# A change to a kernel

A Trainium2 kernel in Tile for eight cores. Each change is traced through the code before it is run; then its result is given, and at the end why.

## The inputs

From the reference program:

~~~python
kernel_name = 'mk_cond_seq_d1_seqx_r2_88543b'
~~~

The reference program's inputs, by name, type and shape, before any split over the cores:

~~~text
x: bfloat16 [4, 1024, 512]
cond_1024: bfloat16 [4, 512]
L0_cond_ln_g: bfloat16 [512]
L0_cond_ln_b: bfloat16 [512]
L0_cond_Wg: bfloat16 [512, 512]
L0_cond_bg: bfloat16 [512]
L0_cond_Wb: bfloat16 [512, 512]
L0_cond_bb: bfloat16 [512]
L0_cond_Wqkv: bfloat16 [1536, 512]
L0_cond_bqkv: bfloat16 [1536]
L0_cond_Wp: bfloat16 [512, 512]
L0_cond_bp: bfloat16 [512]
L0_cond_W1: bfloat16 [2048, 512]
L0_cond_b1: bfloat16 [2048]
L0_cond_W2: bfloat16 [512, 2048]
L0_cond_b2: bfloat16 [512]
~~~

## The kernel

This version passes the check below.

~~~python
import concourse.bass as bass
import concourse.tile as tile
from concourse import mybir
from concourse.libnrt import (
    PhysicalAddress,
    get_dma_mask_from_physical,
    logical_to_physical_core_id,
)
from concourse.masks import make_identity
BF = mybir.dt.bfloat16
F32 = mybir.dt.float32
ACTF = mybir.ActivationFunctionType
ALU = mybir.AluOpType
POOL = mybir.EngineType.Pool
SP = mybir.EngineType.SP
PE = mybir.EngineType.PE
ACT = mybir.EngineType.Activation
DVE = mybir.EngineType.DVE
EPS = 1e-5
SHIFT = 56.0
LOW, HIGH = 1e-36, 1e32
SECTIONS = [(0, 3, g) for g in range(3)] + [(t, 1, 3) for t in range(3)] + [(3, 1, g) for g in range(4)]
INV = 1.0 / 512.0 ** 0.5
def input_shard_spec():
    return {
        "x": (("core_a", "core_b"), "hbm", None),
        "cond_1024": (("core_a", "core_b"), None),
    }
def _peer(arm, rank):
    lg = arm.logical - arm.logical % 8 + rank
    phys = logical_to_physical_core_id(lg, arm.node_id_4)
    pa = PhysicalAddress.from_phys(phys, node_id=arm.node_id_4)
    mask = get_dma_mask_from_physical(arm.pa.phys, phys)
    return pa.pnc, pa.rid, mask
def kernel(tc, ins, outs):
    nc = tc.nc
    with (
        tc.sbuf_pool(name="const", bufs=1) as cp,
        tc.sbuf_pool(name="pbuf", bufs=8) as pp,
        tc.sbuf_pool(name="work", bufs=2) as wp,
        tc.psum_pool(name="ps_s", bufs=1) as ps_s,
        tc.psum_pool(name="ps_o", bufs=1) as ps_o,
        tc.psum_pool(name="ps_m", bufs=1) as ps_m,
    ):
        k = _Kernel()
        k.tc, k.nc, k.ins, k.out = tc, nc, ins, outs[0]
        k.cp, k.pp, k.wp, k.ps_s, k.ps_o, k.ps_m = cp, pp, wp, ps_s, ps_o, ps_m
        k.KV = [[cp.tile([128, 512 + 4 * 132], BF, name=f"kv{s}{g}") for g in range(4)] for s in range(2)]
        k.rx = [cp.tile([128, 7, 512], BF, name=f"rx{t}") for t in range(3)]
        k.rx3 = [cp.tile([128, 7, 256], BF, name=f"rx3{t}") for t in range(2)]
        k.flags = cp.tile([128, 8, 1], F32, name="flags")
        k.rxf = nc.dram_tensor("rxf", [7, 128, 4, 512], BF)
        k.yf = cp.tile([128, 4, 512], BF, name="yf")
        k.y = [cp.tile([128, 512], BF, name=f"y{t}") for t in range(3)]
        k.y3 = [cp.tile([128, 256], BF, name=f"y3{t}") for t in range(2)]
        with tc.collective(
            replica_groups=[list(range(8))],
            shared_outs=[t[:] for t in k.KV[1] + k.rx + k.rx3 + [k.flags]] + [k.rxf[:, :, :, :]],
            sems=11,
        ) as cc:
            k.cc = cc
            with tc.manual_schedule(engines={PE, ACT, DVE, POOL}):
                k.held, k.used = set(), [0, 1]
                k.head()
                k.main()
                k.guard()
class _Kernel:
    def W(self, n):
        return self.ins["L0_cond_" + n]
    def head(self):
        tc, nc, cp, wp = self.tc, self.nc, self.cp, self.wp
        W = self.W
        x, cond = self.ins["x"], self.ins["cond_1024"]
        wg = cp.tile([128, 4, 512], BF, name="wg")
        wb = cp.tile([128, 4, 512], BF, name="wb")
        wp_n = self.wp_n = cp.tile([128, 4, 512], BF, name="wp_n")
        wq_n = self.wq_n = cp.tile([128, 4, 3, 512], BF, name="wq_n")
        xs = self.xs = cp.tile([128, 4, 512], BF, name="xs")
        condb = cp.tile([128, 512], BF, name="condb")
        vecs = cp.tile([4, 4 * 128 + 384], BF, name="vecs")
        bpb = self.bpb = cp.tile([128, 512], BF, name="bpb")
        xr = x[0, :, :].rearrange("(t p) d -> p t d", p=128)
        wqr = W("Wqkv")[:, :].rearrange("(t p c) d -> p t c d", t=4, c=3)
        nat = lambda n: W(n)[:, :].rearrange("(t p) d -> p t d", p=128)
        v4 = lambda n: W(n)[:].rearrange("(t p) -> t p", t=4)
        epst = cp.tile([128, 1], F32, name="epst")
        nc.vector.memset(epst[:], EPS)
        warm = cp.tile([128, 1], F32, name="warm")
        nc.scalar.activation(warm[:], epst[:], ACTF.Exp)
        nc.scalar.dma_start(out=condb[:], in_=cond[0:1, :].partition_broadcast(128))
        for i, n in enumerate(("ln_g", "bg", "ln_b", "bb")):
            nc.scalar.dma_start(out=vecs[:, i * 128:(i + 1) * 128], in_=v4(n))
        for t0, t1 in ((0, 1), (1, 2), (2, 4)):
            nc.sync.dma_start(out=xs[:, t0:t1, :], in_=xr[:, t0:t1, :])
        nc.sync.dma_start(out=wg[:], in_=nat("Wg"))
        nc.sync.dma_start(out=wq_n[:, 0, 0:2, :], in_=wqr[:, 0, 0:2, :])
        nc.sync.dma_start(out=vecs[:, 512:896], in_=v4("bqkv"))
        nc.sync.dma_start(out=wb[:], in_=nat("Wb"))
        nc.sync.dma_start(out=wq_n[:, 0, 2, :], in_=wqr[:, 0, 2, :])
        for g in range(1, 4):
            nc.sync.dma_start(out=wq_n[:, g, :, :], in_=wqr[:, g, :, :])
        nc.sync.dma_start(out=wp_n[:], in_=nat("Wp"))
        nc.sync.dma_start(out=bpb[:], in_=W("bp")[:].rearrange("(o d) -> o d", o=1).partition_broadcast(128))
        zer = self.zer = cp.tile([128, 512], BF, name="zer")
        nc.vector.memset(zer[:], 0.0)
        ident = self.ident = cp.tile([128, 128], BF, name="ident")
        make_identity(nc, ident[:])
        ident4 = ident[0:4, 0:4]
        ones1 = self.ones1 = cp.tile([1, 128], BF, name="ones1")
        nc.vector.memset(ones1[:], 1.0)
        for g in range(4):
            vv = self.KV[0][g][:, 512:].rearrange("p (t h e) -> p t h e", t=4, h=4)
            nc.vector.memset(vv[:, :, :, 32:33], 1.0)
        nhalf = self.nhalf = cp.tile([128, 4], F32, name="nhalf")
        nc.vector.memset(nhalf[:], -0.5)
        wT = self.wT = [[cp.tile([128, 4, 128], BF, name=f"wT{g}{c}") for c in range(3)] for g in range(4)]
        hT = self.hT = [cp.tile([128, 512], BF, name=f"hT{k}") for k in range(4)]
        self.qT = [cp.tile([128, 512], BF, name=f"qT{g}") for g in range(4)]
        self.qb = [cp.tile([128, 1], F32, name=f"qb{g}") for g in range(4)]
        self.vb = [cp.tile([128, 1], F32, name=f"vb{g}") for g in range(4)]
        gam = cp.tile([128, 4], F32, name="gam")
        ga = cp.tile([128, 4], F32, name="ga")
        ba = self.ba = cp.tile([128, 4], F32, name="ba")
        A = self.A = cp.tile([128, 4], F32, name="A")
        C = self.C = cp.tile([128, 4], F32, name="C")
        Cb = self.Cb = cp.tile([128, 4], BF, name="Cb")
        mv = cp.tile([128, 4, 2], F32, name="mv")
        ve = cp.tile([128, 4], F32, name="ve")
        rstd = cp.tile([128, 4], F32, name="rstd")
        xh = [cp.tile([128, 512], BF, name=f"xh{t}") for t in range(4)]
        gm = self.gm = [cp.tile([128, 512], BF, name=f"gm{t}") for t in range(4)]
        nmr = cp.tile([128, 2], F32, name="nmr")
        vT = cp.tile([128, 28], F32, name="vT")
        lng, bg, lnb, bb = (vT[:, i * 4:(i + 1) * 4] for i in range(4))
        self.bq, self.bv = vT[:, 16:20], vT[:, 24:28]
        def accum(src, dst):
            jk = wp.tile([128, 512], BF, name="jk", tag="jk")
            nc.scalar.activation(jk[:], src, ACTF.Copy, accum_out=dst)
        st = [wp.tile([128, 6], F32, name=f"st{t}") for t in range(4)]
        for p in (0, 2):
            for t in (p, p + 1):
                nc.vector.bn_stats(out=st[t][:], in_=xs[:, t, :])
            if p:
                nc.vector.scalar_tensor_tensor(out=nmr[:], in0=mv[:, 0:2, 0], scalar=-1.0, in1=rstd[:, 0:2],
                                               op0=ALU.mult, op1=ALU.mult)
            for t in (p, p + 1):
                nc.vector.bn_aggr(out=mv[:, t, :], in_=st[t][:])
            nc.vector.tensor_scalar(out=ve[:, p:p + 2], in0=mv[:, p:p + 2, 1], scalar1=EPS, scalar2=None, op0=ALU.add)
            nc.gpsimd.tensor_tensor(out=rstd[:, p:p + 2], in0=ve[:, p:p + 2], in1=nhalf[:, 0:2], op=ALU.pow)
        def dot(src, dst):
            jv = wp.tile([128, 512], BF, name="jv", tag="jv")
            nc.vector.scalar_tensor_tensor(out=jv[:], in0=src, scalar=1.0, in1=condb[:],
                                           op0=ALU.mult, op1=ALU.mult, accum_out=dst)
        for t in (0, 1):
            nc.scalar.activation(xh[t][:], xs[:, t, :], ACTF.Identity, scale=rstd[:, t:t + 1], bias=nmr[:, t:t + 1])
        for t in (1, 2):
            nc.vector.tensor_mul(out=gm[t][:], in0=wg[:, t, :], in1=condb[:])
            accum(gm[t][:], ga[:, t:t + 1])
        dot(wg[:, 3, :], ga[:, 3:4])
        for t in (2, 3):
            nc.vector.tensor_scalar(out=xh[t][:], in0=xs[:, t, :], scalar1=mv[:, t, 0:1],
                                    scalar2=rstd[:, t:t + 1], op0=ALU.subtract, op1=ALU.mult)
        dot(wg[:, 0, :], ga[:, 0:1])
        self.busy(14)
        th = [self.ps_s.tile([128, 3 - i, 1024], BF, name=f"th{i}", tag=f"s{3 - i}") for i in range(2)]
        vps = self.ps_o.tile([128, 512], BF, name="vps", tag="o")
        bq3 = vecs[:, 512:896].rearrange("t (p c) -> t p c", c=3)
        def xT(t):
            for k in range(4):
                nc.tensor.transpose(th[k % 2][:, k // 2, t * 128:(t + 1) * 128],
                                    xh[t][:, k * 128:(k + 1) * 128], ident[:])
        xT(0)
        xT(1)
        tw, _ = self.mtile([128, 2, 4, 128], BF)
        for c in (0, 1):
            for k in range(4):
                nc.tensor.transpose(tw[:, c, k, :], wq_n[:, 0, c, k * 128:(k + 1) * 128], ident[:])
        for i in range(4):
            nc.tensor.transpose(vps[:, i * 4:(i + 1) * 4], vecs[:, i * 128:(i + 1) * 128], ident4)
        for c in range(3):
            nc.tensor.transpose(vps[:, 16 + c * 4:20 + c * 4], bq3[:, :, c], ident4)
        xT(2)
        xT(3)
        nc.vector.tensor_copy(out=vT[:], in_=vps[:, 0:28])
        for c in (0, 1):
            nc.scalar.activation(wT[0][c][:], tw[:, c, :, :], ACTF.Copy)
        nc.vector.tensor_add(out=gam[:], in0=ga[:], in1=bg)
        nc.vector.tensor_mul(out=A[:], in0=gam[:], in1=lng)
        qw, _ = self.mtile([128, 512], F32)
        for k in range(4):
            nc.tensor.matmul(qw[:], lhsT=wT[0][0][:, k, :], rhs=wb[:, k, :], start=(k == 0), stop=(k == 3))
        hsrc = lambda k: th[k % 2][:, k // 2, 0:512]
        for k in (0, 2, 3):
            nc.vector.tensor_scalar(out=hT[k][:], in0=hsrc(k), scalar1=A[:, k:k + 1], scalar2=None, op0=ALU.mult)
        nc.scalar.activation(hT[1][:], hsrc(1), ACTF.Copy, scale=A[:, 1:2])
        for t in range(4):
            nc.gpsimd.tensor_mul(out=gm[t][:], in0=wb[:, t, :], in1=condb[:])
        pj = [self.ps_s.tile([128, 3 - i, 512], F32, name=f"pj{i}", tag=f"s{3 - i}")[:, 0, :] for i in range(2)]
        for k in (0, 1, 2, 3):
            nc.tensor.matmul(pj[0], lhsT=wT[0][1][:, k, :], rhs=hT[k][:], start=(k == 0), stop=(k == 3))
        for k in (0, 1, 2, 3):
            nc.tensor.matmul(pj[1], lhsT=wT[0][0][:, k, :], rhs=hT[k][:], start=(k == 0), stop=(k == 3))
        t1 = self.t1 = cp.tile([128, 4], F32, name="t1")
        t1b = cp.tile([128, 4], BF, name="t1b")
        qd = cp.tile([128, 1], F32, name="qd")
        jq = wp.tile([128, 512], BF, name="jv", tag="jv")
        nc.vector.tensor_mul(out=t1[:], in0=gam[:], in1=lnb)
        nc.vector.tensor_add(out=t1[:], in0=t1[:], in1=bb)
        nc.vector.tensor_copy(out=t1b[:], in_=t1[:])
        nc.vector.scalar_tensor_tensor(out=jq[:], in0=qw[:], scalar=1.0, in1=condb[:],
                                       op0=ALU.mult, op1=ALU.mult, accum_out=qd[:])
        nc.vector.tensor_add(out=qd[:], in0=qd[:], in1=self.bq[:, 0:1])
        qv = self.mtile([128, 512], F32)[0]
        for k in range(4):
            nc.tensor.matmul(qv[:, 0:1], lhsT=wT[0][0][:, k, :], rhs=t1b[:, k:k + 1], start=(k == 0), stop=(k == 3))
        tv = self.ps_o.tile([128, 4, 128], BF, name="tv", tag="o")
        for k in range(4):
            nc.tensor.transpose(tv[:, k, :], wq_n[:, 0, 2, k * 128:(k + 1) * 128], ident[:])
        nc.vector.tensor_add(out=self.qb[0][:], in0=qv[:, 0:1], in1=qd[:])
        nc.scalar.activation(self.KV[0][0][:, 0:512], pj[0], ACTF.Copy)
        nc.scalar.activation(wT[0][2][:], tv[:], ACTF.Copy)
        nc.vector.tensor_scalar(out=self.qT[0][:, 0:256], in0=pj[1][:, 0:256], scalar1=self.qb[0][:], scalar2=None,
                                op0=ALU.add)
        nc.scalar.activation(self.qT[0][:, 256:512], pj[1][:, 256:512], ACTF.Identity, bias=self.qb[0][:])
        self.v0 = self.proj_pieces(0, 2)
        for f in self.v0[:2]:
            f()
    def beta(self):
        nc, cp = self.nc, self.cp
        A, C = self.A, self.C
        for t in range(4):
            jv = self.wp.tile([128, 512], BF, name="jv", tag="jv")
            nc.vector.tensor_scalar(out=jv[:], in0=self.gm[t][:], scalar1=1.0, scalar2=0.0, op0=ALU.mult, op1=ALU.add,
                                    accum_out=self.ba[:, t:t + 1])
        nc.vector.tensor_add(out=self.Cb[:], in0=self.ba[:], in1=self.t1[:])
        nc.vector.tensor_add(out=C[:], in0=self.ba[:], in1=self.t1[:])
        scr = nc.dram_tensor("ac_scr", [2, 512], F32)
        self.Abc = cp.tile([128, 512], F32, name="Abc")
        self.Cbc = cp.tile([128, 512], F32, name="Cbc")
        for i, (v, dst) in enumerate(((A, self.Abc), (C, self.Cbc))):
            nc.sync.dma_start(out=scr[i, :].rearrange("(k p) -> p k", p=128), in_=v[:])
            nc.sync.dma_start(out=dst[:], in_=scr[i:i + 1, :].partition_broadcast(128))
    def mtile(self, shape, dtype, hold=False):
        b = min((b for b in range(2) if b not in self.held), key=lambda b: self.used[b])
        if hold:
            self.held.add(b)
        self.touch(b)
        return self.ps_m.tile(shape, dtype, name=f"m{b}", tag=f"m{b}"), b
    def touch(self, b):
        self.used[b] = max(self.used) + 1
    def busy(self, n):
        for _ in range(n):
            w, _ = self.mtile([128, 512], F32)
            self.nc.tensor.matmul(w[:], lhsT=self.zer[:, 0:128], rhs=self.zer[:], start=True, stop=True,
                                  skip_group_check=True)
    def bias_mm(self, g, b, which=(0, 2)):
        nc = self.nc
        for i in which:
            for k in range(4):
                nc.tensor.matmul(b[:, i:i + 1], lhsT=self.wT[g][i][:, k, :], rhs=self.Cb[:, k:k + 1],
                                 start=(i == which[0] and k == 0), stop=(k == 3), skip_group_check=True)
        if 0 in which:
            nc.vector.tensor_add(out=self.qb[g][:], in0=b[:, 0:1], in1=self.bq[:, g:g + 1])
        if 2 in which:
            nc.vector.tensor_scalar(out=self.vb[g][:], in0=b[:, 2:3], scalar1=self.bv[:, g:g + 1], scalar2=INV,
                                    op0=ALU.add, op1=ALU.mult)
    def send_kv(self, g):
        cc = self.cc
        for arm in self.tc.SwitchCoreId([POOL]):
            pid, rid, mask = _peer(arm, (arm.logical % 8) ^ 1)
            cc.remote_dma(self.KV[1][g][:], self.KV[0][g][:], remote_sem=cc.sems[g], pid=pid, routing_id=rid,
                          dma_engine_mask=mask)
        cc.wait_inc(cc.sems[g], 16, acquire=[self.KV[1][g][:]])
    def wT_piece(self, g, c):
        nc = self.nc
        m, _ = self.mtile([128, 4, 128], BF)
        for k in range(4):
            nc.tensor.transpose(m[:, k, :], self.wq_n[:, g, c, k * 128:(k + 1) * 128], self.ident[:])
        nc.vector.tensor_copy(out=self.wT[g][c][:], in_=m[:])
    def wpT_piece(self, c):
        nc = self.nc
        m, _ = self.mtile([128, 512], BF)
        for d in range(4):
            nc.tensor.transpose(m[:, d * 128:(d + 1) * 128], self.wp_n[:, d, c * 128:(c + 1) * 128], self.ident[:])
        nc.vector.tensor_copy(out=self.wpT[:, c, :], in_=m[:])
    def bias_piece(self, g, which=(0, 2)):
        self.bias_mm(g, self.mtile([128, 256], F32)[0], which)
    def proj_pieces(self, g, c):
        nc, st = self.nc, {}
        def piece(j):
            if j == 0:
                st["m"], st["b"] = self.mtile([128, 512], F32, hold=True)
            m = st["m"]
            self.touch(st["b"])
            if j == 3:
                self.held.remove(st["b"])
            if c < 2:
                nc.tensor.matmul(m[:], lhsT=self.wT[g][c][:, j, :], rhs=self.hT[j][:], start=(j == 0), stop=(j == 3))
            else:
                for k in range(4):
                    nc.tensor.matmul(m[:, j * 128:(j + 1) * 128], lhsT=self.hT[k][:, j * 128:(j + 1) * 128],
                                     rhs=self.wT[g][2][:, k, :], start=(j == 0 and k == 0), stop=(k == 3),
                                     skip_group_check=True)
            if j == 3:
                if c == 0:
                    nc.vector.tensor_scalar(out=self.qT[g][:], in0=m[:], scalar1=self.qb[g][:],
                                            scalar2=None, op0=ALU.add)
                elif c == 1:
                    nc.vector.tensor_copy(out=self.KV[0][g][:, 0:512], in_=m[:])
                else:
                    vv = self.KV[0][g][:, 512:].rearrange("p (t h e) -> p t h e", t=4, h=4)
                    nc.vector.tensor_copy(out=vv[:, :, :, 0:32], in_=m[:].rearrange("p (t h e) -> p t h e", t=4, h=4))
                    self.send_kv(g)
        return [lambda j=j: piece(j) for j in range(4)]
    def oT_piece(self, g):
        nc = self.nc
        m, _ = self.mtile([128, 512], BF)
        for t in range(3):
            nc.tensor.transpose(m[:, t * 128:(t + 1) * 128], self.o_sb[:, t, g * 128:(g + 1) * 128], self.ident[:])
        nc.vector.tensor_scalar(out=self.oT[g][:], in0=m[:, 0:384], scalar1=INV, scalar2=self.vb[g][:],
                                op0=ALU.mult, op1=ALU.add)
    def out_pieces(self, t):
        nc, wp, st = self.nc, self.wp, {}
        h1 = lambda: st["h1"][:]
        def mm(c):
            if c == 0:
                st["m"], st["b"] = self.mtile([128, 512], F32, hold=True)
            self.touch(st["b"])
            if c == 3:
                self.held.remove(st["b"])
            nc.tensor.matmul(st["m"][:], lhsT=self.oTs(t, c), rhs=self.wpT[:, c, :],
                             start=(c == 0), stop=(c == 3))
            if c == 3:
                st["h1"] = wp.tile([128, 512], F32, name="h1", tag="h1")
                nc.vector.tensor_add(out=h1(), in0=st["m"][:], in1=self.xb[:, t, :])
        def stats():
            nm = ("st2", 6), ("mv2", 2), ("r2", 1), ("u", 512), ("hc", 512)
            for name, w in nm:
                st[name] = wp.tile([128, w], F32, name=name, tag=name)
            nc.vector.bn_stats(out=st["st2"][:], in_=h1())
            nc.vector.bn_aggr(out=st["mv2"][:], in_=st["st2"][:])
            nc.vector.tensor_scalar(out=st["r2"][:], in0=st["mv2"][:, 1:2], scalar1=EPS, scalar2=None, op0=ALU.add)
            nc.gpsimd.tensor_tensor(out=st["r2"][:], in0=st["r2"][:], in1=self.nhalf[:, 0:1], op=ALU.pow)
            nc.gpsimd.tensor_add(out=st["hc"][:], in0=h1(), in1=self.Cbc[:])
        def scale():
            nc.vector.scalar_tensor_tensor(out=st["u"][:], in0=h1(), scalar=st["mv2"][:, 0:1], in1=self.Abc[:],
                                           op0=ALU.subtract, op1=ALU.mult)
        def last():
            nc.vector.scalar_tensor_tensor(out=self.y[t][:], in0=st["u"][:], scalar=st["r2"][:], in1=st["hc"][:],
                                           op0=ALU.mult, op1=ALU.add)
            nc.sync.dma_start(out=self.out[0, t * 128:(t + 1) * 128, :], in_=self.y[t][:])
            self.to_rank0([(self.rx[t], self.y[t], self.cc.sems[4 + t], t, slice(0, 512))])
        return [lambda c=c: mm(c) for c in range(4)] + [stats, scale, last]
    def to_rank0(self, parts):
        nc, cc = self.nc, self.cc
        ov = self.out[:, :, :].rearrange("b (s t p) d -> p (b s) t d", s=2, t=4)
        for arm in self.tc.SwitchCoreId([POOL, SP]):
            r = arm.logical % 8
            if r:
                pid, rid, mask = _peer(arm, 0)
                for rx, y, sem, t, cols in parts:
                    cc.remote_dma(rx[:, r - 1, :], y[:], remote_sem=sem, pid=pid, routing_id=rid, dma_engine_mask=mask)
            else:
                total = sum(_peer(arm, k)[2].bit_count() for k in range(1, 8))
                for rx, y, sem, t, cols in parts:
                    cc.wait_inc(sem, total, acquire=[rx[:]])
                    nc.sync.dma_start(out=ov[:, 1:8, t, cols], in_=rx[:])
    def slots(self):
        fills = []
        for sec, (q0, nq, g) in enumerate(SECTIONS):
            cells = [(s, kt, q) for s in (0, 1) for kt in range(4) for q in range(nq)]
            for i in range(0, len(cells), 4):
                runs = []
                for s, kt, q in cells[i:i + 4]:
                    if runs and runs[-1][:2] == [s, kt]:
                        runs[-1][3] += 1
                    else:
                        runs.append([s, kt, q, 1])
                fills += [(sec, g, h, runs) for h in range(4)]
        res = []
        while fills:
            n = 3 - len(res) % 2
            res.append(fills[:n])
            fills = fills[n:]
        return res
    def qk(self, i, sl):
        nc = self.nc
        nb = 3 - i % 2
        s = self.ps_s.tile([128, nb, 512], F32, name="s", tag=f"s{nb}")
        for b, (sec, g, h, runs) in enumerate(sl):
            c0 = 0
            for src, kt, q, n in runs:
                qc = (SECTIONS[sec][0] + q) * 128
                nc.tensor.matmul(
                    s[:, b, c0:c0 + n * 128],
                    lhsT=self.KV[src][g][32 * h:32 * h + 32, kt * 128:(kt + 1) * 128],
                    rhs=self.qT[g][32 * h:32 * h + 32, qc:qc + n * 128],
                    start=True, stop=True, tile_position=(32 * h, 0), skip_group_check=True)
                c0 += n * 128
        p = self.pp.tile([128, 3, 512], BF, name="p", tag="p")
        n = len(sl)
        nc.scalar.activation(p[:, 0:n, :], s[:, 0:n, :], ACTF.Exp, bias=-SHIFT)
        return [(f, p, b) for b, f in enumerate(sl)]
    def pv(self, f, p, b):
        nc = self.nc
        sec, g, h, runs = f
        cells = 32 * SECTIONS[sec][1]
        if sec not in self.left:
            self.left[sec] = cells
            self.o = self.ps_o.tile([128, 512], F32, name="o", tag="o")
        j = 0
        for src, kt, q, n in runs:
            vv = self.KV[src][g][:, 512:].rearrange("p (t h e) -> p t h e", t=4, h=4)[:, kt, h, :]
            for qq in range(q, q + n):
                c0 = qq * 132 + h * 33
                nc.tensor.matmul(self.o[:, c0:c0 + 33], lhsT=p[:, b, j * 128:(j + 1) * 128], rhs=vv,
                                 start=(self.left[sec] == cells), stop=(self.left[sec] == 1),
                                 skip_group_check=True)
                self.left[sec] -= 1
                j += 1
        if self.left[sec] == 0:
            self.normalize(*SECTIONS[sec])
            return True
        return False
    def normalize(self, q0, nq, g):
        nc, wp = self.nc, self.wp
        oc = wp.tile([128, 3, 4, 33], F32, name="oc", tag="oc")
        rc = self.rc[:, q0:q0 + nq, g, :, :]
        osb = self.o_sb[:, q0:q0 + nq, g * 128:(g + 1) * 128].rearrange("p q (h e) -> p q h e", h=4)
        ov = self.o[:, 0:nq * 132].rearrange("p (q h e) -> p q h e", q=nq, h=4)
        if nq > 1:
            nc.vector.tensor_copy(out=oc[:, 0:nq], in_=ov)
            nc.vector.reciprocal(out=rc, in_=oc[:, 0:nq, :, 32:33])
            nc.gpsimd.tensor_mul(out=osb, in0=oc[:, 0:nq, :, 0:32], in1=rc.to_broadcast([128, nq, 4, 32]))
        else:
            nc.vector.reciprocal(out=rc, in_=ov[:, :, :, 32:33])
            nc.vector.tensor_mul(out=osb, in0=ov[:, :, :, 0:32], in1=rc.to_broadcast([128, nq, 4, 32]))
    def main(self):
        nc, cp = self.nc, self.cp
        self.left = {}
        self.o_sb = cp.tile([128, 4, 512], BF, name="o_sb")
        self.oT = [cp.tile([128, 384], BF, name=f"oT{g}") for g in range(3)]
        self.oT1 = {(t, g): cp.tile([128, 128], BF, name=f"oT{t}{g}")
                    for t, g in [(0, 3), (1, 3), (2, 3), (3, 0), (3, 1), (3, 2), (3, 3)]}
        self.rc = cp.tile([128, 4, 4, 4, 1], F32, name="rc")
        self.wpT = cp.tile([128, 4, 512], BF, name="wpT")
        self.xb = cp.tile([128, 3, 512], F32, name="xb")
        slots = self.slots()
        n = len(slots)
        chain, single = [], []
        put = lambda i, f: single.append((i, f))
        run = []
        chain += [(0, f) for f in self.v0[2:]]
        run += [self.beta]
        run += [lambda c=c: self.wT_piece(1, c) for c in (1, 0, 2)]
        run += [lambda: self.bias_piece(0, (2,)), lambda: self.bias_piece(1)]
        nv = len(run)
        for g in (1, 2, 3):
            for c in (1, 0, 2):
                a = self.proj_pieces(g, c)
                if c == 1 and g > 1:
                    a.insert(1, lambda g=g: self.bias_piece(g))
                if g < 3:
                    a.insert(-2, lambda g=g, c=c: self.wT_piece(g + 1, c))
                else:
                    a.insert(-2, lambda c=c: self.wpT_piece(c))
                run += a
        for i, f in enumerate(run):
            chain.append((1 if i < nv else 2 + (i - nv) * 26 // (len(run) - nv), f))
        chain.append((29, lambda: self.wpT_piece(3)))
        for i in (28, 30, 31, 32, 33, 34, 37, 40, 41, 44, 45, 46):
            put(i + 0.9, lambda: self.busy(1))
        for g, i in enumerate((13, 22, 32)):
            put(i, lambda g=g: self.oT_piece(g))
        def xb(t):
            nc.gpsimd.tensor_add(out=self.xb[:, t, :], in0=self.xs[:, t, :], in1=self.bpb[:])
        for t in range(3):
            put(16 + 3 * t, lambda t=t: xb(t))
        put(30, self.tail_rows)
        for t, i in enumerate((34, 37, 41)):
            put(i, lambda t=t: self.tr1(t, 3))
            pc = self.out_pieces(t)
            chain += [(i + 1 + j // 2, pc[j]) for j in range(4)]
            for j in range(3):
                put(i + 2.5 + j, pc[4 + j])
        put(45, lambda: self.tr1(3, 0))
        put(47, lambda: self.tr1(3, 1))
        b = self.base_pieces()
        for j, i in zip((0, 1, 2, 4, 5, 6, 7, 3, 8), (45, 46, 46, 48, 48, 49, 49, 50, 50)):
            chain.append((i, b[j]))
        single.sort(key=lambda e: e[0])
        queue, hold = [], None
        for i in range(n):
            new = self.qk(i, slots[i])
            if hold is not None and i > hold[1]:
                hold = None
            while queue and queue[0][3] <= i - 2:
                f, p, b, _ = queue[0]
                if hold is not None and f[0] != hold[0]:
                    break
                queue.pop(0)
                if self.pv(f, p, b):
                    hold = f[0], i + (SECTIONS[f[0]][1] == 1)
            queue += [(f, p, b, i) for f, p, b in new]
            while True:
                c, d = (bool(q) and q[0][0] <= i for q in (chain, single))
                if not c and not d:
                    break
                (single if d and (self.held or not c) else chain).pop(0)[1]()
        for _, fn in sorted(chain + single, key=lambda e: e[0]):
            fn()
        self.tail(queue)
    def tail_rows(self):
        nc, cp = self.nc, self.cp
        r = cp.tile([1, 512], F32, name="bc_r")
        self.bc_hi = cp.tile([1, 512], BF, name="bc_hi")
        self.bc_lo = cp.tile([1, 512], BF, name="bc_lo")
        nc.vector.tensor_add(out=r[:], in0=self.Cbc[0:1, :], in1=self.bpb[0:1, :])
        nc.vector.tensor_copy(out=self.bc_hi[:], in_=r[:])
        nc.vector.tensor_sub(out=self.bc_lo[:], in0=r[:], in1=self.bc_hi[:])
    def base_pieces(self):
        nc = self.nc
        self.h = {}
        def mm(j, lhsT, rhs):
            first = j not in self.h
            if first:
                self.h[j], _ = self.mtile([128, 512], F32, hold=True)
            nc.tensor.matmul(self.h[j][:], lhsT=lhsT[:], rhs=rhs, start=first, stop=False)
        res = []
        for j in range(2):
            res.append(lambda j=j: mm(j, self.ident, self.xs[:, 3, :]))
            if j == 0:
                res.append(lambda: mm(0, self.ones1, self.bpb[0:1, :]))
            else:
                res.append(lambda: mm(1, self.ones1, self.bc_hi[:]))
                res.append(lambda: mm(1, self.ones1, self.bc_lo[:]))
            for g in range(2):
                res.append(lambda j=j, g=g: mm(j, self.oT1[3, g], self.wpT[:, g, :]))
        return res
    def oTs(self, t, g):
        return self.oT[g][:, t * 128:(t + 1) * 128] if t < 3 and g < 3 else self.oT1[t, g][:]
    def tr1(self, t, g, tag=None):
        nc = self.nc
        m = self.ps_s.tile([128, 128], BF, name="t3", tag=tag) if tag else self.mtile([128, 128], BF)[0]
        nc.tensor.transpose(m[:], self.o_sb[:, t, g * 128:(g + 1) * 128], self.ident[:])
        nc.vector.tensor_scalar(out=self.oTs(t, g), in0=m[:], scalar1=INV, scalar2=self.vb[g][:],
                                op0=ALU.mult, op1=ALU.add)
    def tail(self, queue):
        nc, wp = self.nc, self.wp
        last = queue[-1][3]
        free = f"s{2 + last % 2}"
        while queue and queue[0][3] < last:
            f, p, b, _ = queue.pop(0)
            self.pv(f, p, b)
        def pr(g):
            for j in range(2):
                nc.tensor.matmul(self.h[j][:], lhsT=self.oTs(3, g), rhs=self.wpT[:, g, :], start=False, stop=(g == 3))
        self.tr1(3, 2, free)
        while queue:
            f, p, b, _ = queue.pop(0)
            self.pv(f, p, b)
        pr(2)
        self.tr1(3, 3, free)
        pr(3)
        self.flag()
        ha, hb = self.h[0], self.h[1]
        halves = [slice(0, 256), slice(256, 512)]
        st = wp.tile([128, 6], F32, name="st3")
        mv2 = wp.tile([128, 2], F32, name="mv3")
        r2 = wp.tile([128, 1], F32, name="r3")
        u = wp.tile([128, 512], F32, name="u3")
        nc.vector.bn_stats(out=st[:], in_=ha[:])
        nc.vector.bn_aggr(out=mv2[:], in_=st[:])
        nc.vector.tensor_scalar(out=r2[:], in0=mv2[:, 1:2], scalar1=EPS, scalar2=None, op0=ALU.add)
        nc.gpsimd.tensor_tensor(out=r2[:], in0=r2[:], in1=self.nhalf[:, 0:1], op=ALU.pow)
        inc = self.cc.remote_dma_broadcast_einops(self.flags[:], self.mine[:], remote_sem=self.cc.sems[9],
                                                  repeat="R p f -> S p R f")
        nc.vector.scalar_tensor_tensor(out=u[:], in0=ha[:], scalar=mv2[:, 0:1], in1=self.Abc[:],
                                       op0=ALU.subtract, op1=ALU.mult)
        for j, cs in enumerate(halves):
            nc.vector.scalar_tensor_tensor(out=self.y3[j][:], in0=u[:, cs], scalar=r2[:], in1=hb[:, cs],
                                           op0=ALU.mult, op1=ALU.add)
            nc.sync.dma_start(out=self.out[0, 384:512, cs], in_=self.y3[j][:])
        self.to_rank0([(self.rx3[j], self.y3[j], self.cc.sems[7 + j], 3, halves[j]) for j in range(2)])
        self.cc.wait_inc(self.cc.sems[9], inc, acquire=[self.flags[:]])
    def flag(self):
        nc, cp = self.nc, self.cp
        rc = self.rc[:, :, :, :, :].rearrange("p a b c o -> p (a b c o)")
        cl = cp.tile([128, 64], F32, name="cl")
        ne = cp.tile([128, 64], F32, name="ne")
        self.mine = cp.tile([128, 1], F32, name="mine")
        nc.vector.tensor_scalar(out=cl[:], in0=rc, scalar1=LOW, scalar2=HIGH, op0=ALU.max, op1=ALU.min)
        nc.vector.scalar_tensor_tensor(out=ne[:], in0=rc, scalar=1.0, in1=cl[:], op0=ALU.mult, op1=ALU.not_equal,
                                       accum_out=self.mine[:])
    def guard(self):
        tc, nc, cp = self.tc, self.nc, self.cp
        tot = cp.tile([128, 1], BF, name="tot")
        one = cp.tile([128, 1], BF, name="one")
        bad = cp.tile([1, 1], mybir.dt.int32, name="bad")
        nc.vector.memset(one[:], 1.0)
        with nc.allow_low_precision("only zero or not matters"):
            nc.vector.reduce_sum(out=tot[:], in_=self.flags[:, :, 0], axis=mybir.AxisListType.X)
        m = self.ps_o.tile([1, 1], F32, name="cnt", tag="o")
        nc.tensor.matmul(m[:], lhsT=tot[:], rhs=one[:], start=True, stop=True)
        nc.vector.tensor_copy(out=bad[:], in_=m[:])
        rv = nc.values_load(bad[:], engines=[PE, ACT, DVE, POOL, SP])
        with tc.If(rv > 0, preferred_fallthrough_block=False):
            self.fallback()
    def fallback(self):
        nc, wp = self.nc, self.wp
        for t in range(4):
            for g in range(4):
                for h in range(4):
                    self.exact_head(t, g, h)
                m = self.ps_m.tile([128, 128], BF, name="m0", tag="m0")
                nc.tensor.transpose(m[:], self.o_sb[:, t, g * 128:(g + 1) * 128], self.ident[:])
                nc.vector.tensor_scalar(out=self.oTs(t, g), in0=m[:], scalar1=INV, scalar2=self.vb[g][:],
                                        op0=ALU.mult, op1=ALU.add)
            m = self.ps_m.tile([128, 512], F32, name="m1", tag="m1")
            for g in range(4):
                nc.tensor.matmul(m[:], lhsT=self.oTs(t, g), rhs=self.wpT[:, g, :], start=(g == 0), stop=(g == 3))
            h1 = wp.tile([128, 512], F32, name="h1", tag="h1")
            hc = wp.tile([128, 512], F32, name="hc", tag="hc")
            u = wp.tile([128, 512], F32, name="u", tag="u")
            st = wp.tile([128, 6], F32, name="st2", tag="st2")
            mv = wp.tile([128, 2], F32, name="mv2", tag="mv2")
            r2 = wp.tile([128, 1], F32, name="r2", tag="r2")
            nc.vector.tensor_add(out=h1[:], in0=self.xs[:, t, :], in1=self.bpb[:])
            nc.vector.tensor_add(out=h1[:], in0=m[:], in1=h1[:])
            nc.vector.bn_stats(out=st[:], in_=h1[:])
            nc.vector.bn_aggr(out=mv[:], in_=st[:])
            nc.vector.tensor_scalar(out=r2[:], in0=mv[:, 1:2], scalar1=EPS, scalar2=None, op0=ALU.add)
            nc.gpsimd.tensor_tensor(out=r2[:], in0=r2[:], in1=self.nhalf[:, 0:1], op=ALU.pow)
            nc.vector.tensor_add(out=hc[:], in0=h1[:], in1=self.Cbc[:])
            nc.vector.scalar_tensor_tensor(out=u[:], in0=h1[:], scalar=mv[:, 0:1], in1=self.Abc[:],
                                           op0=ALU.subtract, op1=ALU.mult)
            nc.vector.scalar_tensor_tensor(out=self.yf[:, t, :], in0=u[:], scalar=r2[:], in1=hc[:],
                                           op0=ALU.mult, op1=ALU.add)
            nc.sync.dma_start(out=self.out[0, t * 128:(t + 1) * 128, :], in_=self.yf[:, t, :])
        ov = self.out[:, :, :].rearrange("b (s t p) d -> p (b s) t d", s=2, t=4)
        sem, cc = self.cc.sems[10], self.cc
        for arm in self.tc.SwitchCoreId([POOL, SP]):
            r = arm.logical % 8
            if r:
                pid, rid, mask = _peer(arm, 0)
                cc.remote_dma(self.rxf[r - 1, :, :, :], self.yf[:], remote_sem=sem, pid=pid, routing_id=rid,
                              dma_engine_mask=mask)
            else:
                total = sum(_peer(arm, k)[2].bit_count() for k in range(1, 8))
                cc.wait_inc(sem, total, acquire=[self.rxf[:, :, :, :]])
                for t in range(4):
                    nc.sync.dma_start(out=ov[:, 1:8, t, :], in_=self.rxf[:, :, t, :].rearrange("r p d -> p r d"))
    def exact_head(self, t, g, h):
        nc, wp = self.nc, self.wp
        hs = slice(32 * h, 32 * h + 32)
        s = self.ps_s.tile([128, 2, 512], F32, name="sx", tag="s3")
        for src in range(2):
            nc.tensor.matmul(s[:, src, :], lhsT=self.qT[g][hs, t * 128:(t + 1) * 128], rhs=self.KV[src][g][hs, 0:512],
                             start=True, stop=True, tile_position=(32 * h, 0))
        mx = wp.tile([128, 1], F32, name="mx", tag="mx")
        nc.vector.reduce_max(out=mx[:], in_=s[:], axis=mybir.AxisListType.XY)
        nc.vector.tensor_scalar(out=mx[:], in0=mx[:], scalar1=-1.0, scalar2=None, op0=ALU.mult)
        p = self.pp.tile([128, 3, 512], BF, name="p", tag="p")
        nc.scalar.activation(p[:, 0:2, :], s[:], ACTF.Exp, bias=mx[:])
        pt = self.ps_s.tile([128, 8, 128], BF, name="pt", tag="s2")
        for j in range(8):
            nc.tensor.transpose(pt[:, j, :], p[:, j // 4, (j % 4) * 128:(j % 4 + 1) * 128], self.ident[:])
        pT = self.pp.tile([128, 3, 512], BF, name="p", tag="p")
        nc.vector.tensor_copy(out=pT[:, 0:2, :], in_=pt[:].rearrange("p (a b) c -> p a (b c)", a=2))
        o = self.ps_o.tile([128, 33], F32, name="ox", tag="o")
        for j in range(8):
            vv = self.KV[j // 4][g][:, 512:].rearrange("p (t h e) -> p t h e", t=4, h=4)[:, j % 4, h, :]
            nc.tensor.matmul(o[:], lhsT=pT[:, j // 4, (j % 4) * 128:(j % 4 + 1) * 128], rhs=vv,
                             start=(j == 0), stop=(j == 7))
        rl = wp.tile([128, 1], F32, name="rl", tag="rl")
        nc.vector.reciprocal(out=rl[:], in_=o[:, 32:33])
        c0 = g * 128 + h * 32
        nc.vector.tensor_scalar(out=self.o_sb[:, t, c0:c0 + 32], in0=o[:, 0:32], scalar1=rl[:], scalar2=None,
                                op0=ALU.mult)
~~~

## The check

Each version is built for the chip and then run in the instruction-level simulator with its race detector on. The run must end, and the outputs must be finite and agree with the reference within bounds. A version can fail by a data race, a semaphore race, a deadlock, NaN or inf, wrong values, a read of memory that it has not written, or a refusal by the build. The simulator fills memory that was never written with NaN and refuses most reads of bytes that still belong to an earlier tile. Tile gives a tile its slot at its first write; tiles of one tag take their slots in the order in which the code first writes them, while other ready work may be reordered; a deadlock over slots is found when the kernel is built. The race detector takes semaphore waits and drains, with what follows from them, as order. Queue order serves between TensorE's matmuls and transposes, except in the row-tile case below; on another engine it does not order a compute instruction's write after an earlier compute instruction's read, whatever the distance. It also counts as data races, when nothing orders them, two engines on one PSUM bank and 32-partition quadrant, reads included; two matmuls from different row tiles of one tiling mode into one bank and quadrant; and two Pool instructions in which different Q7 cores both read or both write the same 16 partitions, the cores being counted from each operand's start partition. A wait on an engine's compute instruction covers its earlier compute instructions. Most reads of SBUF or PSUM bytes last written under another tensor's name are refused, padding included.

## Change 1, to the kernel above

~~~diff
--- before.py
+++ after.py
@@ -87,9 +87,10 @@
         nc.vector.memset(epst[:], EPS)
         warm = cp.tile([128, 1], F32, name="warm")
         nc.scalar.activation(warm[:], epst[:], ACTF.Exp)
-        nc.scalar.dma_start(out=condb[:], in_=cond[0:1, :].partition_broadcast(128))
         for i, n in enumerate(("ln_g", "bg", "ln_b", "bb")):
             nc.scalar.dma_start(out=vecs[:, i * 128:(i + 1) * 128], in_=v4(n))
+            if i == 0:
+                nc.scalar.dma_start(out=condb[:], in_=cond[0:1, :].partition_broadcast(128))
         for t0, t1 in ((0, 1), (1, 2), (2, 4)):
             nc.sync.dma_start(out=xs[:, t0:t1, :], in_=xr[:, t0:t1, :])
         nc.sync.dma_start(out=wg[:], in_=nat("Wg"))
@@ -151,77 +152,82 @@
             jv = wp.tile([128, 512], BF, name="jv", tag="jv")
             nc.vector.scalar_tensor_tensor(out=jv[:], in0=src, scalar=1.0, in1=condb[:],
                                            op0=ALU.mult, op1=ALU.mult, accum_out=dst)
+        vps = self.ps_o.tile([128, 512], BF, name="vps", tag="o")
+        bq3 = vecs[:, 512:896].rearrange("t (p c) -> t p c", c=3)
+        self.busy(14)
+        for i in range(4):
+            nc.tensor.transpose(vps[:, i * 4:(i + 1) * 4], vecs[:, i * 128:(i + 1) * 128], ident4)
         for t in (0, 1):
             nc.scalar.activation(xh[t][:], xs[:, t, :], ACTF.Identity, scale=rstd[:, t:t + 1], bias=nmr[:, t:t + 1])
         for t in (1, 2):
             nc.vector.tensor_mul(out=gm[t][:], in0=wg[:, t, :], in1=condb[:])
             accum(gm[t][:], ga[:, t:t + 1])
-        dot(wg[:, 3, :], ga[:, 3:4])
+        nc.vector.tensor_copy(out=vT[:, 0:16], in_=vps[:, 0:16])
         for t in (2, 3):
             nc.vector.tensor_scalar(out=xh[t][:], in0=xs[:, t, :], scalar1=mv[:, t, 0:1],
                                     scalar2=rstd[:, t:t + 1], op0=ALU.subtract, op1=ALU.mult)
+        dot(wg[:, 3, :], ga[:, 3:4])
         dot(wg[:, 0, :], ga[:, 0:1])
-        self.busy(14)
         th = [self.ps_s.tile([128, 3 - i, 1024], BF, name=f"th{i}", tag=f"s{3 - i}") for i in range(2)]
-        vps = self.ps_o.tile([128, 512], BF, name="vps", tag="o")
-        bq3 = vecs[:, 512:896].rearrange("t (p c) -> t p c", c=3)
+        hps = [th[0][:, 0, :], th[1][:, 0, :], th[0][:, 1, :], th[0][:, 2, :]]
         def xT(t):
             for k in range(4):
-                nc.tensor.transpose(th[k % 2][:, k // 2, t * 128:(t + 1) * 128],
-                                    xh[t][:, k * 128:(k + 1) * 128], ident[:])
+                nc.tensor.transpose(hps[k][:, t * 128:(t + 1) * 128], xh[t][:, k * 128:(k + 1) * 128], ident[:])
         xT(0)
-        xT(1)
         tw, _ = self.mtile([128, 2, 4, 128], BF)
         for c in (0, 1):
             for k in range(4):
                 nc.tensor.transpose(tw[:, c, k, :], wq_n[:, 0, c, k * 128:(k + 1) * 128], ident[:])
-        for i in range(4):
-            nc.tensor.transpose(vps[:, i * 4:(i + 1) * 4], vecs[:, i * 128:(i + 1) * 128], ident4)
+        xT(1)
+        xT(2)
+        xT(3)
         for c in range(3):
             nc.tensor.transpose(vps[:, 16 + c * 4:20 + c * 4], bq3[:, :, c], ident4)
-        xT(2)
-        xT(3)
-        nc.vector.tensor_copy(out=vT[:], in_=vps[:, 0:28])
         for c in (0, 1):
             nc.scalar.activation(wT[0][c][:], tw[:, c, :, :], ACTF.Copy)
+        nc.scalar.activation(vT[:, 16:28], vps[:, 16:28], ACTF.Copy)
         nc.vector.tensor_add(out=gam[:], in0=ga[:], in1=bg)
         nc.vector.tensor_mul(out=A[:], in0=gam[:], in1=lng)
+        t1 = self.t1 = cp.tile([128, 4], F32, name="t1")
+        t1b = cp.tile([128, 4], BF, name="t1b")
+        qd = cp.tile([128, 1], F32, name="qd")
+        nc.gpsimd.tensor_mul(out=t1[:], in0=gam[:], in1=lnb)
+        nc.gpsimd.tensor_add(out=t1[:], in0=t1[:], in1=bb)
+        nc.gpsimd.tensor_copy(out=t1b[:], in_=t1[:])
         qw, _ = self.mtile([128, 512], F32)
         for k in range(4):
             nc.tensor.matmul(qw[:], lhsT=wT[0][0][:, k, :], rhs=wb[:, k, :], start=(k == 0), stop=(k == 3))
-        hsrc = lambda k: th[k % 2][:, k // 2, 0:512]
+        tv = self.ps_o.tile([128, 4, 128], BF, name="tv", tag="o")
+        for k in range(4):
+            nc.tensor.transpose(tv[:, k, :], wq_n[:, 0, 2, k * 128:(k + 1) * 128], ident[:])
         for k in (0, 2, 3):
-            nc.vector.tensor_scalar(out=hT[k][:], in0=hsrc(k), scalar1=A[:, k:k + 1], scalar2=None, op0=ALU.mult)
-        nc.scalar.activation(hT[1][:], hsrc(1), ACTF.Copy, scale=A[:, 1:2])
+            nc.vector.tensor_scalar(out=hT[k][:], in0=hps[k][:, 0:512], scalar1=A[:, k:k + 1], scalar2=None,
+                                    op0=ALU.mult)
+        nc.scalar.activation(hT[1][:], hps[1][:, 0:512], ACTF.Copy, scale=A[:, 1:2])
+        nc.scalar.activation(wT[0][2][:], tv[:], ACTF.Copy)
         for t in range(4):
             nc.gpsimd.tensor_mul(out=gm[t][:], in0=wb[:, t, :], in1=condb[:])
-        pj = [self.ps_s.tile([128, 3 - i, 512], F32, name=f"pj{i}", tag=f"s{3 - i}")[:, 0, :] for i in range(2)]
+        pk = self.ps_s.tile([128, 3, 512], F32, name="pk", tag="s3")[:, 0, :]
         for k in (0, 1, 2, 3):
-            nc.tensor.matmul(pj[0], lhsT=wT[0][1][:, k, :], rhs=hT[k][:], start=(k == 0), stop=(k == 3))
-        for k in (0, 1, 2, 3):
-            nc.tensor.matmul(pj[1], lhsT=wT[0][0][:, k, :], rhs=hT[k][:], start=(k == 0), stop=(k == 3))
-        t1 = self.t1 = cp.tile([128, 4], F32, name="t1")
-        t1b = cp.tile([128, 4], BF, name="t1b")
-        qd = cp.tile([128, 1], F32, name="qd")
+            nc.tensor.matmul(pk, lhsT=wT[0][1][:, k, :], rhs=hT[k][:], start=(k == 0), stop=(k == 3))
         jq = wp.tile([128, 512], BF, name="jv", tag="jv")
-        nc.vector.tensor_mul(out=t1[:], in0=gam[:], in1=lnb)
-        nc.vector.tensor_add(out=t1[:], in0=t1[:], in1=bb)
-        nc.vector.tensor_copy(out=t1b[:], in_=t1[:])
         nc.vector.scalar_tensor_tensor(out=jq[:], in0=qw[:], scalar=1.0, in1=condb[:],
                                        op0=ALU.mult, op1=ALU.mult, accum_out=qd[:])
         nc.vector.tensor_add(out=qd[:], in0=qd[:], in1=self.bq[:, 0:1])
+        pq = self.ps_s.tile([128, 2, 512], F32, name="pq", tag="s2")[:, 0, :]
         qv = self.mtile([128, 512], F32)[0]
         for k in range(4):
-            nc.tensor.matmul(qv[:, 0:1], lhsT=wT[0][0][:, k, :], rhs=t1b[:, k:k + 1], start=(k == 0), stop=(k == 3))
-        tv = self.ps_o.tile([128, 4, 128], BF, name="tv", tag="o")
+            nc.tensor.matmul(qv[:, 256:257], lhsT=wT[0][0][:, k, :], rhs=t1b[:, k:k + 1], start=(k == 0), stop=(k == 3))
         for k in range(4):
-            nc.tensor.transpose(tv[:, k, :], wq_n[:, 0, 2, k * 128:(k + 1) * 128], ident[:])
-        nc.vector.tensor_add(out=self.qb[0][:], in0=qv[:, 0:1], in1=qd[:])
-        nc.scalar.activation(self.KV[0][0][:, 0:512], pj[0], ACTF.Copy)
-        nc.scalar.activation(wT[0][2][:], tv[:], ACTF.Copy)
-        nc.vector.tensor_scalar(out=self.qT[0][:, 0:256], in0=pj[1][:, 0:256], scalar1=self.qb[0][:], scalar2=None,
+            nc.tensor.matmul(pq[:, 0:256], lhsT=wT[0][0][:, k, :], rhs=hT[k][:, 0:256], start=(k == 0), stop=(k == 3))
+        nc.vector.tensor_add(out=self.qb[0][:], in0=qv[:, 256:257], in1=qd[:])
+        pr = self.mtile([128, 256], F32)[0]
+        for k in range(4):
+            nc.tensor.matmul(pr[:], lhsT=wT[0][0][:, k, :], rhs=hT[k][:, 256:512], start=(k == 0), stop=(k == 3))
+        nc.scalar.activation(self.KV[0][0][:, 0:512], pk, ACTF.Copy)
+        nc.vector.tensor_scalar(out=self.qT[0][:, 0:256], in0=pq[:, 0:256], scalar1=self.qb[0][:], scalar2=None,
                                 op0=ALU.add)
-        nc.scalar.activation(self.qT[0][:, 256:512], pj[1][:, 256:512], ACTF.Identity, bias=self.qb[0][:])
+        nc.scalar.activation(self.qT[0][:, 256:512], pr[:], ACTF.Identity, bias=self.qb[0][:])
         self.v0 = self.proj_pieces(0, 2)
         for f in self.v0[:2]:
             f()
@@ -451,17 +457,19 @@
         put = lambda i, f: single.append((i, f))
         run = []
         chain += [(0, f) for f in self.v0[2:]]
-        run += [self.beta]
-        run += [lambda c=c: self.wT_piece(1, c) for c in (1, 0, 2)]
-        run += [lambda: self.bias_piece(0, (2,)), lambda: self.bias_piece(1)]
-        nv = len(run)
+        run += [lambda: self.wT_piece(1, 1)]
+        nv = 1
         for g in (1, 2, 3):
             for c in (1, 0, 2):
                 a = self.proj_pieces(g, c)
                 if c == 1 and g > 1:
                     a.insert(1, lambda g=g: self.bias_piece(g))
+                if g == 1 and c == 1:
+                    a.insert(2, lambda: self.wT_piece(1, 0))
+                    a += [self.beta, lambda: self.wT_piece(1, 2), lambda: self.bias_piece(0, (2,)),
+                          lambda: self.bias_piece(1)]
                 if g < 3:
-                    a.insert(-2, lambda g=g, c=c: self.wT_piece(g + 1, c))
+                    a.insert(-2 if g > 1 or c != 1 else 3, lambda g=g, c=c: self.wT_piece(g + 1, c))
                 else:
                     a.insert(-2, lambda c=c: self.wpT_piece(c))
                 run += a
~~~

### Trace

1. The hunks, in diff order.
 - DMA hunk: the `condb` load moves behind the `ln_g` load, on the ACT queue.
 - Head hunk, transposes: `vps` (tag `o`) and `busy(14)` move up. `vT` is filled in two parts, columns 0:16 by DVE and 16:28 by ACT. `dot(wg[:, 3, :])` moves after the `xh` writes. `hps` remaps the four `th` banks, and `xT` is reordered around `tw`.
 - Head hunk, arithmetic: `t1`, `t1b` move to Pool, and `tv` moves earlier. `pj` becomes `pk` (tag `s3`) and `pq` (tag `s2`), with a new `pr` from `mtile`. `qv` uses column 256.
 - `main` hunk: `run` starts with one `wT_piece(1, 1)` and `nv = 1`. `beta`, the other `wT_piece(1, ·)` calls and the bias pieces go into the list for g=1, c=1.

2. `condb` load. Its readers `dot`, `tensor_mul`, `jq` all follow in code and depend on the tile, so the later position on the queue only delays them. Closed.

3. `vps` in two parts. PE writes 0:16, DVE reads 0:16 with `vT[:, 0:16]`, PE then writes 16:28, and ACT reads 16:28. Could the PE write meet the DVE read in the one bank? Tile orders accesses of two engines to one bank within a tensor. Is there a cycle? The first four transposes need only `vecs`, `ident` and the busy matmuls. The DVE copy needs them and the DVE work written before it. The second group needs the DVE copy and `vecs[:, 512:896]`. None of these waits on a later instruction. The outputs are unit-step bf16 with four columns on 4-byte boundaries, which meets the whole-word rule for 2-byte transposes in the Trainium skill's PSUM page. Closed.

4. `hps`. k=0 is `th[0]` bank 0, k=1 is `th[1]` bank 0, and k=2 and 3 are `th[0]` banks 1 and 2. `th[0]` has three banks of 1024 bf16 (2 KiB each), so the indices fit. `xT(0..3)` fills columns 0:512 of each, and the readers use `hps[k][:, 0:512]`. All are written before being read. Closed.

5. Pool arithmetic. `t1`, `t1b`, `gam`, `lnb` and `bb` are all SBUF, legal for Pool, and start at partition 0, so each core rereads its own 16 partitions. `gam` needs all of `ga`: columns 1 and 2 come from `accum`, 3 and 0 from `dot`. `bg`, `lng`, `lnb` and `bb` lie in `vT[:, 0:16]`, written by DVE. `self.bq` lies in 16:20, written by ACT. Closed.

6. PSUM slots in head. `used` starts at [0, 1]; fourteen busy tiles alternate m0, m1. Then `tw` is m0, `qw` m1, `qv` m0, `pr` m1, and `v0` holds m0.
 - `qw` waits for `wT[0][0]`.
 - `tv` needs `vps` released by the ACT copy of 16:28, which precedes `hT[1]` on ACT.
 - `qv` needs `tw` read by the two ACT copies.
 - `pr` needs `qw` read by `jq`, which precedes the `qb` add on DVE.
 - `v0` needs `qv` read by the `qb` add.
 - `pk` needs `th[0]` read by three DVE ops, and `pq` needs `th[1]` read by ACT.

 Every wait points to earlier code, so there is no cycle. `qv[:, 256:257]` is inside its 512 columns. Closed.

7. Order inside `run` for g=1. The list for c=1 starts as p0..p3. `insert(2, ...)` gives p0, p1, wT10, p2, p3. The `+=` adds beta, wT12, bias0, bias1. `insert(3, ...)` puts wT21 after wT10. The result is p0, p1, wT10, wT21, p2, p3, beta, wT12, bias0, bias1: ten pieces. `bias_piece(1)` needs `Cb` (beta), `wT[1][0]` and `wT[1][2]`, all earlier. `proj_pieces(1, 1)` needs `wT[1][1]`, which is `run[0]`. While p0 holds one bank, wT10 and wT21 use the other in turn. Internal order closes.

8. Do the pieces come early enough for `qk`? The length of `run` is 1 + (10+5+5) + (6+5+5) + (6+5+5) = 53. With `nv = 1` the divisor is 52, so piece m = i − nv is placed at `2 + m * 26 // 52` = 2 + m//2.
 - g=1, c=1 takes m = 0..9; its p3, writing the K part of `KV[0][1]`, is m=5, slot 4.
 - g=1, c=0 takes m = 10..14 as p0, p1, wT20, p2, p3. Its p3, the only write of `qT[1]`, is m=14: slot 2 + 7 = 9.
 - g=1, c=2 takes m = 15..19; its p3 (V and `send_kv(1)`) is slot 11.

9. When is `qT[1]` first read? Section 0 is (0, 3, 0): 2·4·3 = 24 cells, six groups, times four heads, so fills 0..23. Section 1 has g=1 and begins at fill 24. Slots take 3, 2, 3, 2, ...; slots 0..8 take 5·3 + 4·2 = 23 fills. Slot 9 takes `3 - 9 % 2` = 2 fills: 23 and 24. So `qk(9, ...)` issues `rhs=self.qT[g][32 * h:32 * h + 32, qc:qc + n * 128]` with g=1, h=0, first run n=3, columns 0:384.

10. Does the chain run first in iteration 9? The loop body begins with `new = self.qk(i, slots[i])`; the chain is popped only at its end under `q[0][0] <= i`. In iteration 8 an entry marked 9 is not popped. No `single` entry comes before slot 13. So the matmul on `qT[1]` is issued before `nc.vector.tensor_scalar(out=self.qT[g][:], ...)` for g=1. `qT[1]` is a `cp` tile of its own name with no memset or other earlier writer (head writes `qT[0]` only). Program order gives the read no producer, so no dependency can delay it, and PE is under `manual_schedule`.

11. Check of this count against the passing code: there nv=6 and len(run)=6+15+16+16=53, divisor 47. The p3 of (1, 0) is m=9, slot 2 + 234//47 = 6, which is before 9. The count agrees with a passing version; the added pieces in the g=1 list moved it to 9.

12. Other deadlines. V of g=1 at slot 11: at i=11 the last fill of section 0 sets `hold` to (0, 11), so fill 24's `pv` waits until i=12, in time. Section 2 starts at slot 19 (fills through 18 total 48); `qT[2]` ends at m=30, slot 17. Section 3 starts in slot 28 (fills 70..72); `qT[3]` ends at m=46, slot 25. `tail_rows` at 30 follows beta. These close; only `qT[1]` misses.

13. Weighing: head's PSUM and Pool changes close. The certain fault, on every schedule, is the read of `qT[1]` in slot 9 before any write of that tile. The forecast is a read of never-written memory; NaN in the scores or a builder refusal would be the same fault showing under another label.

Verdict before the run: it reads memory that it has not written, or goes out of bounds (chance of passing: 4 in 100).

### Result

The version read memory that it had not written, or went out of bounds.

~~~text
concourse.bass_interp.WorkerFailure: Worker process crashed during simulation: 1 (exit code 1), 2 (exit code 1), 3 (exit code 1), 5 (exit code 1), 6 (exit code 1)
Worker 1 raised RuntimeError: Attempt to read data for sbuf tensor qT1_199 (id: 57) accessed memory that's uninitialized
(The other workers' errors are in this exception's `raised`, and on stderr.)
~~~

## Trying a fix

Steps 8 to 10 found this fault: the uninitialized `qT1_199` of worker 1 is `qT[1]`, read by `qk` in slot 9 while its only writer, run index 15 (m=14), is popped at the end of slot 9. One slot earlier is enough; `nv = 2` gives 2 + 13*26//51 = 8 and keeps the new order of the pieces.

~~~diff
--- before.py
+++ after.py
@@ -459,5 +459,5 @@
         chain += [(0, f) for f in self.v0[2:]]
         run += [lambda: self.wT_piece(1, 1)]
-        nv = 1
+        nv = 2
         for g in (1, 2, 3):
             for c in (1, 0, 2):
~~~

`qT[1]` is now written at the end of slot 8, before `qk(9, ...)`. No piece of `run` moves later; only the first piece of g=1, c=1 joins slot 1, behind the `wT[1][1]` that it reads. V of g=1 stays at slot 11, before its first `pv` in 12; g=2 and g=3 keep their margins. The main risk is a fault in the rewritten head, or a race, that the early crash hid. Chance of passing: 86 in 100.

The patched version passed the check.

The pass confirms that writing `qT[1]` one slot earlier cures the fault, and that no second fault stops the rewritten head; the patched version was not run on a chip. Order of the pieces and the rest of the change stay. It shifts the placement a little: every second piece of `run` moves one slot earlier, and the first projection piece of g=1 moves into slot 1, which the change had left with one piece. The margin is thin, since slot 8 is the last that serves. No other place needs mending.

## Why change 1 failed

Tile derives order from program order: a read that the code writes ahead of a tile's only writer has no producer to wait for, so no schedule can save it. The rule comes from the code and the message. Before the change, six pieces shared slot 1, and the writer came three slots ahead of its reader.

A chip would be harmed (not run): by the code, the matmul would take whatever bytes lay in that buffer as queries, and nothing later recomputes those scores unless `guard` happens to trigger.

The trace in hindsight. The forecast was right, and steps 8 to 10 decided it. The result settles step 13's doubt over the label: the simulator stopped at the uninitialised read itself, with no NaN report and no build refusal. Step 12's other deadlines, `qT[2]` at slot 17 against 19 and `qT[3]` at slot 25 against 28, recount correctly, but the failing run does not test them. The patched version writes both one slot earlier, at 16 and 24, and passes. No step rests on left-out lines.

To carry over. When pieces are added to or reordered in a list that is spread over slots by its length, or when the point where the spreading starts moves (here `nv`, while the length stayed 53), recompute the slot of every writer and compare it with the slot of its first reader, counting whether the reader is emitted before or after the pieces of that slot.
